# A change to a kernel

A Trainium2 kernel in raw Bass. Each change is traced through the code before it is run; then its result is given, and at the end why.

## The inputs

From the reference program:

~~~python
kernel_name = 'mk_seq_postln_d1_jaxref_r8_3d1f8f'
~~~

The reference program's inputs, by name, type and shape:

~~~text
L0_attn_x: float32 [16, 256, 128]
L0_attn_u_w: float32 [128, 384]
L0_attn_u_b: float32 [384]
L0_attn_v_w: float32 [128, 384]
L0_attn_v_b: float32 [384]
L0_attn_o_w: float32 [384, 128]
L0_attn_o_b: float32 [128]
L0_attn_pos_w: float32 [1, 64]
L0_attn_pos_b: float32 [64]
L0_attn_lw0: float32 [64, 64]
L0_attn_lb0: float32 [64]
L0_attn_lw1: float32 [64, 64]
L0_attn_lb1: float32 [64]
L0_attn_lw2: float32 [64, 64]
L0_attn_lb2: float32 [64]
L0_attn_out_w: float32 [64, 384]
L0_attn_out_b: float32 [384]
L0_ffn_slot_query: float32 [1, 16, 128]
L0_ffn_d_Wq: float32 [128, 128]
L0_ffn_d_Wk: float32 [128, 128]
L0_ffn_d_Wv: float32 [128, 128]
L0_ffn_d_Wo: float32 [128, 128]
L0_ffn_d_bq: float32 [128]
L0_ffn_d_bk: float32 [128]
L0_ffn_d_bv: float32 [128]
L0_ffn_d_bo: float32 [128]
L0_ffn_c_Wq: float32 [128, 128]
L0_ffn_c_Wk: float32 [128, 128]
L0_ffn_c_Wv: float32 [128, 128]
L0_ffn_c_Wo: float32 [128, 128]
L0_ffn_c_bq: float32 [128]
L0_ffn_c_bk: float32 [128]
L0_ffn_c_bv: float32 [128]
L0_ffn_c_bo: float32 [128]
L0_ffn_e_ln_g: float32 [16, 128]
L0_ffn_e_ln_b: float32 [16, 128]
L0_ffn_e_W1: float32 [16, 128, 512]
L0_ffn_e_b1: float32 [16, 512]
L0_ffn_e_Wg: float32 [16, 128, 512]
L0_ffn_e_bg: float32 [16, 512]
L0_ffn_e_W2: float32 [16, 512, 128]
L0_ffn_e_b2: float32 [16, 128]
~~~

## The kernel

This version passes the check below. Parts that the changes do not touch are left out, as marked.

~~~python
from contextlib import ExitStack
import numpy as np
import concourse.bass as bass
from concourse import mybir
F32 = mybir.dt.float32
BF16 = mybir.dt.bfloat16
ALU = mybir.AluOpType
ACT = mybir.ActivationFunctionType
AX = mybir.AxisListType
P = 128
B = 16
N = 256
D = 128
CH = 384
NC = CH // P
R = 64
NF = 256
NQ = NF // P
H = 16
DH = D // H
S = 16
HS = H * S
# ... lines 23 to 27 left out
LN_EPS = 1e-5
RMS_EPS = 1e-8
SCALE = float(1.0 / np.sqrt(DH))
SHARED = 10752
PAIRS = B // 2
W_MAIN = {"u_w": CH, "o_w": NC * D, "u_b": NC}
W_SLOT = {"d_Wq": D, "d_WkT": D, "d_Wv": D, "d_Wo": D, "c_Wq": D, "c_Wk": D, "c_Wv": D, "c_Wo": D,
# ... lines 35 to 41 stand in the diff
    at, out = 0, {}
    for name, width in widths.items():
        out[name] = slice(at, at + width)
        at += width
    return out, at
def later(j, p, k):
    return j + (p + k) // 2, (p + k) % 2
def build(nc, xT, x, v_w, w_main, w_slot, w_const, w_pos, w_lin, rows, dft_t, dft_f, dft_i, experts, bias_1, bias_g, out):
# ... lines 50 to 53 left out
    pos_at, pos_n = columns(W_POS)
    with ctx:
        def sb(name, shape, dt=F32):
            return ctx.enter_context(nc.sbuf_tensor(name, shape, dt))
        def sem(name):
            return ctx.enter_context(nc.semaphore(name))
        shared = sb("shared", [P, SHARED])
        top = [0]
        def phase():
            top[0] = 0
        def part_of(shape):
            n = int(np.prod(shape))
            v = shared[:, top[0]:top[0] + n]
            top[0] += n
            assert top[0] <= SHARED
            if len(shape) == 1:
                return v
            names = "abcd"[:len(shape)]
            return v.rearrange(f"p ({' '.join(names)}) -> p {' '.join(names)}",
                               **dict(zip(names[1:], shape[1:])))
        vw_sb = sb("vw_sb", [P, CH])
# ... lines 75 to 81 stand in the diff
        exp_sb = sb("exp_sb", [P, H, 3 * FF])
        def main(name):
            return main_sb[:, main_at[name]]
# ... lines 85 to 88 left out
        def pos(name):
            return pos_sb[:, pos_at[name]]
        ident = const("ident")
        minus_half = sb("minus_half", [P, 2])
        plus_half = sb("plus_half", [P, 2])
        ve_sb = sb("ve_sb", [P, 2])
        ones_bf = sb("ones_bf", [P, P], BF16)
        row_parts = sb("row_parts", [P, ROWS], BF16)
# ... lines 97 to 113 stand in the diff
        ri = part_of([NQ, CH])
        ir = part_of([NQ, CH])
        Y_r = part_of([NQ, CH])
        Y_i = part_of([NQ, CH])
        odd_sb = part_of([NC, P])
        y_sb = part_of([NC, 2, P])
        g_sb = part_of([NC, 2, P])
        res_sb = sb("res_sb", [P, 2, D])
        st_sb = sb("st_sb", [P, 2, 6])
        mv_sb = sb("mv_sb", [P, 2, 2])
        rstd_sb = sb("rstd_sb", [P, 2])
        x1_sb = sb("x1_sb", [P, 2, 2, D])
        x1T_sb = sb("x1T_sb", [P, 2, N])
        v2_sb = sb("v2_sb", [P, 2, 2, D])
# ... lines 128 to 134 stand in the diff
        row_lo = odd_sb.rearrange("p c n -> p (c n)")[0:3, 0:ROWS // 2].bitcast(BF16)
        row_res = rr[0:3, :, :].rearrange("p a b -> p (a b)")[:, 0:ROWS]
        row_res2 = ii[0:3, :, :].rearrange("p a b -> p (a b)")[:, 0:ROWS]
        row_sum = ri[0:3, :, :].rearrange("p a b -> p (a b)")[:, 0:ROWS]
        row_sum2 = ir[0:3, :, :].rearrange("p a b -> p (a b)")[:, 0:ROWS]
# ... lines 140 to 143 left out
        x1_in = sb("x1_in", [P, 2, N])
# ... lines 145 to 147 left out
        dA = sb("dA", [P, HS])
        dc = sb("dc", [P, 2])
# ... lines 150 to 172 left out
        top[0] = SHARED - 2 * GROUPS * FF
# ... lines 174 to 181 left out
        ckT = sb("ckT", [P, B, S])
        cvT = sb("cvT", [P, B, S])
        phase()
        kb = part_of([2, H, S])
        vb = part_of([2, H, S])
        cqT = part_of([2, N])
        vo = part_of([2, 2, D])
# ... lines 189 to 199 stand in the diff
        l_vw, l_pos, l_const, l_rows, l_lin = sem("l_vw"), sem("l_pos"), sem("l_const"), sem("l_rows"), sem("l_lin")
        l_main, l_slot, l_t, l_f, l_i, l_x = (sem("l_main"), sem("l_slot"), sem("l_t"), sem("l_f"), sem("l_i"),
                                             [sem("l_x0"), sem("l_x1")])
        l_v2 = [sem("l_v20"), sem("l_v21")]
        l_x1 = [sem("l_x10"), sem("l_x11")]
        l_exp = [sem("l_exp0"), sem("l_exp1")]
        st_x1 = [sem("st_x10"), sem("st_x11")]
        st_x1T = [sem("st_x1T0"), sem("st_x1T1")]
        st_v2 = [sem("st_v20"), sem("st_v21")]
        st_out = [sem("st_out0"), sem("st_out1")]
        s_ones, s_rowstep, s_rows = sem("s_ones"), sem("s_rowstep"), sem("s_rows")
        s_pchain, s_pact, s_ptr, s_pactT, s_plin = (sem("s_pchain"), sem("s_pact"), sem("s_ptr"), sem("s_pactT"),
                                                    sem("s_plin"))
        s_coef, s_Aps, s_A = sem("s_coef"), sem("s_Aps"), sem("s_A")
        s_pms, s_prms, s_half = sem("s_pms"), sem("s_prms"), sem("s_half")
        s_seen = sem("s_seen")
        s_ve, c_ve, e_ve, e_rstd = sem("s_ve"), sem("c_ve"), sem("e_ve"), sem("e_rstd")
        s_dq, s_dqb, s_dA, s_prep, s_pchain2 = sem("s_dq"), sem("s_dqb"), sem("s_dA"), sem("s_prep"), sem("s_pchain2")
        s_vps, s_v, s_sum, s_diff = sem("s_vps"), sem("s_v"), sem("s_sum"), sem("s_diff")
        s_fwd, s_prod, s_Y = sem("s_fwd"), sem("s_prod"), sem("s_Y")
        s_ups, s_u, s_inv, s_odd, s_y, s_g = (sem("s_ups"), sem("s_u"), sem("s_inv"), sem("s_odd"), sem("s_y"),
                                              sem("s_g"))
        s_ops, s_res, s_bn, s_mv, s_rstd, s_x1 = (sem("s_ops"), sem("s_res"), sem("s_bn"), sem("s_mv"),
                                                  sem("s_rstd"), sem("s_x1"))
        s_xtps, s_x1T, s_v2ps, s_v2 = sem("s_xtps"), sem("s_x1T"), sem("s_v2ps"), sem("s_v2")
        d_sps, d_max, d_mc, d_nb, d_p, d_tps, d_pT = (sem("d_sps"), sem("d_max"), sem("d_mc"), sem("d_nb"),
                                                      sem("d_p"), sem("d_tps"), sem("d_pT"))
        d_rec, d_zps, d_z, d_ops, d_o = sem("d_rec"), sem("d_zps"), sem("d_z"), sem("d_ops"), sem("d_o")
# ... lines 228 to 234 stand in the diff
                                                              sem("c_bn"), sem("c_mv"), sem("c_rstd"), sem("c_y"))
        def wait(eng, semaphore, n):
            if isinstance(n, int) and n <= 0:
                return
            eng.wait_ge(semaphore, n)
        def steps(eng, step, before, after, first, last):
            def one(t):
                step(t // 2, t % 2, lambda k: 0 <= t + k < B)
            lo = before // 2
            hi = (B - after) // 2
            for t in range(first, 2 * lo):
                one(t)
            with eng.Fori(lo, hi) as j:
                step(j, 0, lambda k: True)
                step(j, 1, lambda k: True)
            for t in range(2 * hi, last):
                one(t)
        block = ctx.enter_context(nc.Block())
# ... lines 253 to 263 stand in the diff
            sp.dma_start(main_sb[:, :], w_main).then_inc(l_main, 16)
            sp.dma_start(dft_i_sb[:, :, :, :], dft_i).then_inc(l_i, 16)
            sp.dma_start(slot_sb[:, :], w_slot).then_inc(l_slot, 16)
            def step(j, p, has):
                t = 2 * j + p
                ja, pa = later(j, p, -2)
                jb, pb = later(j, p, -1)
                if has(0):
                    wait(sp, l_exp[p], 16 * j)
                    sp.dma_start(exp_sb[:, bass.ds(t, 1), :].rearrange("p a f -> p (a f)"),
                                 experts[bass.ds(t, 1), :, :].rearrange("a p f -> p (a f)")).then_inc(l_exp[p], 16)
                if has(0):
                    wait(sp, s_res, t - 1)
# ... lines 277 to 289 left out
                if has(-1):
                    jb, pb = later(j, p, -1)
                    sp.wait_ge(s_x1, t)
                    sp.dma_start(x1_out[bass.ds(2 * jb + pb, 1), :, :].rearrange("a p n -> p (a n)"),
                                 x1_sb[:, pb, :, :].rearrange("p h d -> p (h d)")).then_inc(st_x1[pb], 16)
            steps(sp, step, 4, 2, 0, B + 2)
            for p in range(2):
                sp.wait_ge(st_v2[p], 16 * PAIRS)
                sp.wait_ge(st_x1[p], 16 * PAIRS)
            sp.dma_start(eb1, bias_1).then_inc(l_bias[0], 16)
            sp.dma_start(ebg, bias_g).then_inc(l_bias[1], 16)
            def values(j, p, has):
                t = 2 * j + p
                wait(sp, d_zps, t - 1)
                sp.dma_start(v2_in[:, p, :], v2_out[bass.ds(t, 1), :, :].rearrange("a p n -> p (a n)")
                             ).then_inc(l_v2[p], 16)
# ... lines 306 to 321 stand in the diff
        def _(pe):
            mm = nc.tensor.matmul
            def project_v(j, p, before):
                for h in range(2):
# ... lines 326 to 328 left out
                    mm(bank[h][:, 0:CH], ones_bf[:, :], row_parts[:, ROW_V:ROW_V + CH],
                       start=False, stop=True).then_inc(s_vps, 1)
            pe.wait_ge(l_const, 16)
            pe.wait_ge(l_lin, 16)
            for layer in range(4):
# ... lines 334 to 349 stand in the diff
                    for c in range(2):
                        last = mm(bank[4][:, HS + c:HS + c + 1], blocks[:, c * P:(c + 1) * P], slot("d_bk"),
                                  start=True, stop=True)
                    last.then_inc(s_dA, 1)
                pe.wait_ge(s_pactT, layer + 1)
                w = lin_sb[:, layer * R:(layer + 1) * R] if layer < 3 else lin_sb[:, 3 * R:3 * R + CH]
                for c in range(2):
                    o = bank[5 + c][:, 0:R] if layer < 3 else bank[5 + c][:, 0:CH]
# ... lines 358 to 367 stand in the diff
            def step(j, p, has):
# ... lines 369 to 375 stand in the diff
                    pe.wait_ge(s_sum, t + 1)
                    for q in range(NQ):
                        final = mm(bank[4 + q][:, 0:CH], dft_f_sb[:, 0, q * P:(q + 1) * P], vs_sb[:, p, :],
# ... lines 379 to 385 left out
                if has(-2):
                    _, pa = later(j, p, -2)
                    pe.wait_ge(s_x1, t - 1)
                    wait(pe, s_v2, t - 2)
                    for h in range(2):
                        final = nc.tensor.transpose(bank[1][:, h * P:(h + 1) * P], x1_sb[:, pa, h, :], ident)
                    final.then_inc(s_xtps, 1)
# ... lines 393 to 398 stand in the diff
                if has(0):
                    if isinstance(t, int) and t == 0:
                        pe.wait_ge(l_main, 16)
# ... lines 402 to 406 left out
                if has(-1):
                    pe.wait_ge(s_g, t)
                    if has(1):
                        pe.wait_ge(s_v, 2 * t + 4)
                    wait(pe, s_res, t - 1)
# ... lines 412 to 417 left out
                if has(-2):
                    _, pa = later(j, p, -2)
# ... lines 420 to 541 left out
            def queries(j, p):
                t = 2 * j + p
                wait(pe, c_q, t)
                mm(bank[0][:, 0:N], slot("c_Wq"), x1T_all[:, bass.ds(t, 1), :].rearrange("p a n -> p (a n)"),
                   start=True, stop=True).then_inc(c_qps, 1)
# ... lines 547 to 589 stand in the diff
                pass
            def v_of(j, p):
                t = 2 * j + p
                for h in range(2):
# ... lines 594 to 597 left out
                    nc.scalar.activation(v_sb[:, h, :], bank[h][:, 0:CH], ACT.Silu).then_inc(s_v, 1)
            v_of(0, 0)
            def step(j, p, has):
# ... lines 601 to 606 left out
                if has(-2):
                    ja, pa = later(j, p, -2)
# ... lines 609 to 622 left out
                if has(-2):
                    ja, pa = later(j, p, -2)
# ... lines 625 to 629 left out
            def weights(j, p):
# ... lines 631 to 634 left out
                for c in range(2):
                    nc.scalar.activation(dP[:, p, c, :], bank[p][:, c * N:(c + 1) * N], ACT.Exp,
                                         bias=dnb[:, p, c:c + 1], scale=SCALE,
# ... lines 638 to 653 left out
            for g in range(GROUPS + 1):
                if g < GROUPS:
                    silus(g)
                if g >= 1:
                    act.wait_ge(e_tr, g)
                    wait(act, e_y, g - 2)
                    nc.scalar.activation(eugT[:, (g - 1) % 2, :], bank[6 + (g - 1) % 2][:, :],
                                         ACT.Copy).then_inc(e_ugT, 1)
            def q_out(j, p):
                t = 2 * j + p
                act.wait_ge(c_qps, t + 1)
                wait(act, c_sps, t - 1)
                nc.scalar.activation(cqT[:, p, :], bank[0][:, 0:N], ACT.Identity, bias=slot("c_bq")).then_inc(c_q, 1)
# ... lines 667 to 692 stand in the diff
            nc.gpsimd.memset(ones_bf[:, :], 1.0).then_inc(s_ones, 1)
            nc.gpsimd.memset(plus_half[:, :], 0.5).then_inc(s_half, 1)
            nc.gpsimd.memset(minus_half[:, :], -0.5).then_inc(s_half, 1)
            nc.gpsimd.memset(eh[:, :, :], 0.0).then_inc(e_zero, 1)
            nc.gpsimd.memset(ones_f[:, :], 1.0).then_inc(e_zero, 1)
# ... lines 698 to 704 stand in the diff
                wait(pool, s_fwd, 2 * (t - 2) + 1)
                tt(vs_sb[:, p, :], v_sb[:, 0, :], v_sb[:, 1, :], ALU.add).then_inc(s_sum, 1)
            sums(0, 0)
            def step(j, p, has):
                t = 2 * j + p
                if has(-1):
                    _, pb = later(j, p, -1)
# ... lines 712 to 714 left out
                    tt(g_sb[:, :, :, :].rearrange("p c h n -> p c (h n)"),
                       y_sb[:, :, :, :].rearrange("p c h n -> p c (h n)"), u_sb[:, pb, :, :],
                       ALU.mult).then_inc(s_g, 1)
                if has(0):
                    wait(pool, s_inv, t)
                    pool.wait_ge(s_prod, 4 * t + 3)
                    tt(Y_r[:, :, :], rr[:, :, :], ii[:, :, :], ALU.subtract).then_inc(s_Y, 1)
                    pool.wait_ge(s_prod, 4 * t + 4)
                    tt(Y_i[:, :, :], ri[:, :, :], ir[:, :, :], ALU.add).then_inc(s_Y, 1)
                if has(1):
                    sums(*later(j, p, 1))
                if has(-1):
                    pool.wait_ge(s_ve, t)
                    tt(rstd_sb[:, :], ve_sb[:, :], minus_half[:, :], ALU.pow).then_inc(s_rstd, 1)
            steps(pool, step, 4, 2, 0, B + 1)
            pool.wait_ge(e_ve, 1)
# ... lines 731 to 832 stand in the diff
                last.then_inc(s_stats, 1)
# ... lines 834 to 843 stand in the diff
                    last = ts(dst[:, h, :], src[:, h, :], mv_sb[:, h, 0:1], rstd_sb[:, h:h + 1], ALU.subtract,
                              ALU.mult)
                last.then_inc(s_dst, 1)
            def difference(j, p):
                t = 2 * j + p
                dve.wait_ge(s_v, 2 * t + 2)
                wait(dve, s_fwd, 2 * (t - 1))
                tt(vd_sb[:, p, :], v_sb[:, 0, :], v_sb[:, 1, :], ALU.subtract).then_inc(s_diff, 1)
            difference(0, 0)
            def unfold(t):
# ... lines 854 to 856 left out
                tt(y_sb[:, :, 0, :], even, odd_sb[:, :, :], ALU.add).then_inc(s_y, 1)
                tt(y_sb[:, :, 1, :], even, odd_sb[:, :, :], ALU.subtract).then_inc(s_y, 1)
            def step(j, p, has):
                t = 2 * j + p
                if has(-2):
                    ja, pa = later(j, p, -2)
# ... lines 863 to 867 left out
                if has(0):
                    wait(dve, s_Y, 2 * t)
                    for n, (o, b, a) in enumerate(((rr, 4, A_r), (ir, 4, A_i), (ii, 6, A_i), (ri, 6, A_r))):
                        dve.wait_ge(s_fwd, 2 * t + 1 + n // 2)
                        for q in range(NQ):
                            last = tt(o[:, q, :], bank[b + q][:, 0:CH], a[:, q, :], ALU.mult)
                        last.then_inc(s_prod, 1)
                if has(1):
                    difference(*later(j, p, 1))
                if has(-1):
                    jb, pb = later(j, p, -1)
                    dve.wait_ge(l_x[pb], 16 * (jb + 1))
                    wait(dve, s_x1, t - 1)
# ... lines 881 to 887 stand in the diff
                dve.wait_ge(d_sps, t + 1)
                wait(dve, d_p, 2 * (t - 1))
                nc.vector.tensor_reduce(dmax[:, p, :], bank[p][:, :].rearrange("p (c n) -> p c n", c=2), AX.X,
                                        ALU.max).then_inc(d_max, 1)
                dve.wait_ge(d_max, t + 1)
                tt(dmc[:, p, :], dmax[:, p, :], dc[:, :], ALU.add).then_inc(d_mc, 1)
                dve.wait_ge(d_mc, t + 1)
                stt(dnb[:, p, :], dmc[:, p, :], -SCALE, dcs[:, :], ALU.mult, ALU.add).then_inc(d_nb, 1)
            bias(0, 0)
            bias(0, 1)
            def dispatch(j, p, has):
# ... lines 899 to 905 left out
                if has(-1):
                    _, pb = later(j, p, -1)
# ... lines 908 to 913 left out
                if has(-2):
                    ja, pa = later(j, p, -2)
# ... lines 916 to 964 left out
            elink(tt(ey[:, :, :], eo[:, :, :], rows_of, ALU.add))
            elink(tt(eo2[:, :, :], ey[:, :, :], bcast(slot("b2T")), ALU.add))
            dve.wait_ge(e_pe, 6)
            elink(ts(ckT[:, :, :].rearrange("p b s -> p (b s)"), bank[0][:, 0:S * B], slot("c_bk"), None, ALU.add))
            elink(ts(cvT[:, :, :].rearrange("p b s -> p (b s)"), bank[0][:, S * B:2 * S * B], slot("c_bv"), None,
# ... lines 970 to 975 stand in the diff
                    nc.vector.tensor_reduce(cmax[:, p, :], s, AX.X, ALU.max).then_inc(c_max, 1)
                    dve.wait_ge(c_max, t + 1)
# ... lines 978 to 1002 stand in the diff
    t = np.arange(N)
    dft_f = np.stack([np.cos(np.outer(centre, theta)), -np.sin(np.outer(centre, theta))], 1)
    dft_t = np.stack([np.cos(np.outer(t, theta)), -np.sin(np.outer(t, theta))], 1).reshape(2, P, 2, NF)
    dft_i = np.stack([np.cos(np.outer(theta, centre)), -np.sin(np.outer(theta, centre))], 1) / NF
    row = np.arange(P)
# ... lines 1008 to 1012 left out
    decay = np.float32(0.99) ** t.astype(np.float32)
    f = lambda a: np.ascontiguousarray(a, dtype=np.float32)
    return dict(dft_f=f(dft_f), dft_t=f(dft_t.transpose(1, 0, 2, 3)),
                dft_i=f(dft_i.reshape(NQ, P, 2, P).transpose(1, 0, 2, 3)), const=f(const),
                index=f(t.reshape(2, P).T), decay=f(decay.reshape(2, P).T), part=f(row[:, None] == np.arange(3)))
def kernel(**inputs):
# ... lines 1019 to 1021 left out
    cat = lambda *parts: np.ascontiguousarray(np.concatenate(parts, 1))
# ... lines 1023 to 1025 left out
    arrays = {
# ... lines 1027 to 1029 left out
        "w_main": cat(a["attn_u_w"], a["attn_o_w"].reshape(NC, P, D).transpose(1, 0, 2).reshape(P, NC * D),
                      col(a["attn_u_b"])),
        "w_slot": cat(a["ffn_d_Wq"], a["ffn_d_Wk"].T, a["ffn_d_Wv"], a["ffn_d_Wo"], a["ffn_c_Wq"], a["ffn_c_Wk"],
                      a["ffn_c_Wv"], a["ffn_c_Wo"], a["ffn_slot_query"][0].T, col(a["ffn_d_bq"]), col(a["ffn_d_bk"]),
                      col(a["ffn_d_bv"]), col(a["ffn_d_bo"]), col(a["ffn_c_bq"]), col(a["ffn_c_bk"]),
# ... lines 1035 to 1044 stand in the diff
                                   a["ffn_e_W2"].reshape(H, NFC, P, D).transpose(0, 2, 1, 3).reshape(H, P, FF)], 2),
        "bias_1": np.broadcast_to(a["ffn_e_b1"].reshape(GROUPS, EG, 1, FF).transpose(1, 2, 0, 3),
                                  (EG, ROW, GROUPS, FF)).reshape(P, GROUPS, FF),
        "bias_g": np.broadcast_to(a["ffn_e_bg"].reshape(GROUPS, EG, 1, FF).transpose(1, 2, 0, 3),
# ... lines 1049 to 1058 left out
~~~

## The check

Each version is built for the chip and then run in the instruction-level simulator with its race detector on. The run must end, and the outputs must be finite and agree with the reference within bounds. A version can fail by a data race, a semaphore race, a deadlock, NaN or inf, wrong values, a read of memory that it has not written, or a refusal by the build. The simulator fills memory that was never written with NaN and refuses most reads of bytes that still belong to an earlier tile.

## Change 1, to the kernel above

~~~diff
--- before.py
+++ after.py
@@ -35,7 +35,7 @@
           "slotT": S, "d_bq": 1, "d_bk": 1, "d_bv": 1, "d_bo": 1, "c_bq": 1, "c_bk": 1, "c_bv": 1,
           "ln_gT": S, "ln_bT": S, "b2T": S}
 W_CONST = {"ident": P, "mean": P, "headmask": HS, "diagmask": 2 * D, "pick": S}
-W_POS = {"pos_w": R, "pos_b": R, "index": 2, "decay": 2, "part": 3}
+W_POS = {"pos_w": R, "pos_b": R, "index": 2, "decay": 2, "part": 3, "lin_b": 3 * R, "out_b": CH}
 ROW_V, ROW_O, ROW_C = 0, CH, CH + D
 ROWS = CH + 2 * D
 def columns(widths):
@@ -75,7 +75,6 @@
         main_sb = sb("main_sb", [P, main_n])
         slot_sb = sb("slot_sb", [P, slot_n])
         const_sb = sb("const_sb", [P, const_n])
-        pos_sb = sb("pos_sb", [P, pos_n])
         rows_sb = sb("rows_sb", [3, ROWS])
         dft_f_sb = sb("dft_f_sb", [P, 2, NF])
         dft_i_sb = sb("dft_i_sb", [P, NQ, 2, P])
@@ -97,17 +96,21 @@
         ph = sb("ph", [P, 2, R])
         psq = sb("psq", [P, 2, R])
         pss = sb("pss", [P, 2])
-        prms = sb("prms", [P, 3, 2])
+        prms = sb("prms", [P, 2])
+        pss2 = sb("pss2", [P, 2])
         pact = sb("pact", [P, 2, R])
-        pactT = sb("pactT", [R + 1, 2, P])
+        pactT = sb("pactT", [R, 2, P])
+        prec = sb("prec", [P, 2])
+        prd = sb("prd", [P, 2])
         A_r = sb("A_r", [P, NQ, CH])
         A_i = sb("A_i", [P, NQ, CH])
         phase()
         xT_sb = sb("xT_sb", [P, 2, N])
         x_sb = sb("x_sb", [P, 2, N])
         v_sb = part_of([2, CH])
-        vs_sb = part_of([2, CH])
-        vd_sb = part_of([2, CH])
+        vsd_sb = part_of([2, 2, CH])
+        vs_sb = vsd_sb[:, :, 0, :]
+        vd_sb = vsd_sb[:, :, 1, :]
         u_sb = part_of([2, NC, N])
         rr = part_of([NQ, CH])
         ii = part_of([NQ, CH])
@@ -128,7 +131,9 @@
         flat_u = u_sb.rearrange("p a c n -> p (a c n)")
         dft_t_sb = flat_u[:, 0:4 * NF].rearrange("p (a b n) -> p a b n", a=2, b=2)
         coef = Y_r
-        lin_sb = y_sb.rearrange("p c h n -> p (c h n)")[0:R + 1, 0:3 * R + CH]
+        pos_sb = vsd_sb[:, 1, :, :].rearrange("p a c -> p (a c)")[:, 0:pos_n]
+        pbd = Y_i
+        lin_sb = y_sb.rearrange("p c h n -> p (c h n)")[0:R, 0:3 * R + CH]
         flat_g = g_sb.rearrange("p c h n -> p (c h n)")
         row_hi = flat_g[0:3, 0:ROWS // 2].bitcast(BF16)
         row_mid = flat_g[0:3, ROWS // 2:ROWS].bitcast(BF16)
@@ -189,11 +194,15 @@
         cmax = sb("cmax", [P, 2, 2 * H])
         cs = part_of([2, 2 * H, S])
         ce = part_of([2, 2 * H, S])
+        cmv = sb("cmv", [P, 2, 2, 2])
+        cve = sb("cve", [P, 2, 2])
+        crstd = sb("crstd", [P, 2, 2])
+        cnb = sb("cnb", [P, 2, 2])
         csum = sb("csum", [P, 2, 2 * H])
         crec = sb("crec", [P, 2, 2 * H])
         cp = part_of([2, 2, HS])
         cPT = part_of([2, 2, N])
-        cres = part_of([2, D])
+        cres = part_of([2, 2, D])
         y_out = part_of([2, 2, D])
         bank = [ctx.enter_context(nc.psum_tensor(f"bank{i}", [P, 512], F32)) for i in range(8)]
         l_xT = [sem("l_xT0"), sem("l_xT1")]
@@ -228,7 +237,8 @@
         e_pe, e_chain, e_in, e_act, e_ug = sem("e_pe"), sem("e_chain"), sem("e_in"), sem("e_act"), sem("e_ug")
         e_up, e_tr, e_ugT, e_y, e_zero = sem("e_up"), sem("e_tr"), sem("e_ugT"), sem("e_y"), sem("e_zero")
         l_bias = [sem("l_bias1"), sem("l_biasg")]
-        c_blk, c_qps, c_q, c_vops, c_vo = sem("c_blk"), sem("c_qps"), sem("c_q"), sem("c_vops"), sem("c_vo")
+        c_kb, c_vb, c_nb = sem("c_kb"), sem("c_vb"), sem("c_nb")
+        c_qps, c_q, c_vops, c_vo = sem("c_qps"), sem("c_q"), sem("c_vops"), sem("c_vo")
         c_sps, c_max, c_sub, c_exp, c_sum, c_rec, c_p = (sem("c_sps"), sem("c_max"), sem("c_sub"), sem("c_exp"),
                                                          sem("c_sum"), sem("c_rec"), sem("c_p"))
         c_tps, c_pT, c_ops, c_res, c_bn, c_mv, c_rstd, c_y = (sem("c_tps"), sem("c_pT"), sem("c_ops"), sem("c_res"),
@@ -253,11 +263,11 @@
         @block.sync
         def _(sp):
             sp.dma_start(pos_sb[:, :], w_pos).then_inc(l_pos, 16)
+            sp.dma_start(const_sb[:, :], w_const).then_inc(l_const, 16)
+            sp.dma_start(lin_sb[:, :], w_lin).then_inc(l_lin, 16)
+            sp.dma_start(rows_sb[:, :], rows).then_inc(l_rows, 16)
             sp.dma_start(xT_sb[:, 0, :], xT[0]).then_inc(l_xT[0], 16)
             sp.dma_start(vw_sb[:, :], v_w).then_inc(l_vw, 16)
-            sp.dma_start(rows_sb[:, :], rows).then_inc(l_rows, 16)
-            sp.dma_start(const_sb[:, :], w_const).then_inc(l_const, 16)
-            sp.dma_start(lin_sb[:, :], w_lin).then_inc(l_lin, 16)
             sp.dma_start(xT_sb[:, 1, :], xT[1]).then_inc(l_xT[1], 16)
             sp.dma_start(dft_t_sb[:, :, :, :], dft_t).then_inc(l_t, 16)
             sp.dma_start(dft_f_sb[:, :, :], dft_f).then_inc(l_f, 16)
@@ -306,16 +316,15 @@
             steps(sp, values, 4, 0, 0, B)
             def residuals(j, p, has):
                 t = 2 * j + p
+                if has(-4):
+                    sp.wait_ge(c_y, t - 3)
+                    sp.dma_start(out[bass.ds(t - 4, 1), :, :].rearrange("a p n -> p (a n)"),
+                                 y_out[:, p, :, :].rearrange("p h d -> p (h d)")).then_inc(st_out[p], 16)
                 if has(0):
                     wait(sp, c_res, t - 1)
                     sp.dma_start(x1_in[:, p, :], x1_out[bass.ds(t, 1), :, :].rearrange("a p n -> p (a n)")
                                  ).then_inc(l_x1[p], 16)
-                if has(-2):
-                    ja, pa = later(j, p, -2)
-                    sp.wait_ge(c_y, t - 1)
-                    sp.dma_start(out[bass.ds(2 * ja + pa, 1), :, :].rearrange("a p n -> p (a n)"),
-                                 y_out[:, pa, :, :].rearrange("p h d -> p (h d)")).then_inc(st_out[pa], 16)
-            steps(sp, residuals, 4, 0, 0, B + 2)
+            steps(sp, residuals, 6, 0, 0, B + 4)
             for p in range(2):
                 sp.wait_ge(st_out[p], 16 * PAIRS)
         @block.tensor
@@ -334,16 +343,16 @@
                 pe.wait_ge(s_pact, layer + 1)
                 for c in range(2):
                     nc.tensor.transpose(bank[7][0:R, c * P:(c + 1) * P], pact[:, c, :], ident).then_inc(s_ptr, 1)
-                if layer == 0:
+                if layer == 1:
                     pe.wait_ge(l_xT[0], 16)
                     pe.wait_ge(l_vw, 16)
                     pe.wait_ge(s_rows, 1)
                     pe.wait_ge(s_ones, 1)
                     project_v(0, 0, 0)
-                if layer == 1:
+                if layer == 2:
                     pe.wait_ge(l_slot, 16)
                     mm(bank[4][:, 0:S], slot("d_Wq"), slot("slotT"), start=True, stop=True).then_inc(s_dq, 1)
-                if layer == 2:
+                if layer == 3:
                     pe.wait_ge(s_dqb, 1)
                     blocks = dq_blocks[:, :, :].rearrange("p h s -> p (h s)")
                     mm(bank[4][:, 0:HS], slot("d_WkT"), blocks, start=True, stop=True)
@@ -358,10 +367,10 @@
                     mm(o, pactT[:, c, :], w, start=True, stop=True).then_inc(s_plin, 1)
             pe.wait_ge(s_coef, 2)
             pe.wait_ge(l_t, 16)
-            pe.wait_ge(s_prep, 1)
+            pe.wait_ge(s_v, 2)
             for part in range(2):
                 for q in range(NQ):
-                    o = bank[4 + 2 * part + q][:, 0:CH]
+                    o = bank[2 * part + q][:, 0:CH]
                     mm(o, dft_t_sb[:, 0, part, q * P:(q + 1) * P], coef[:, 0, :], start=True, stop=False)
                     mm(o, dft_t_sb[:, 1, part, q * P:(q + 1) * P], coef[:, 1, :], start=False,
                        stop=True).then_inc(s_Aps, 1)
@@ -369,7 +378,7 @@
                 t = 2 * j + p
                 if has(0):
                     if isinstance(t, int) and t == 0:
-                        pe.wait_ge(s_A, 4)
+                        pe.wait_ge(s_prep, 1)
                         pe.wait_ge(l_f, 16)
                     else:
                         pe.wait_ge(s_prod, 4 * t)
@@ -393,6 +402,8 @@
                 if has(1):
                     jn, pn = later(j, p, 1)
                     pe.wait_ge(l_xT[pn], 16 * (jn + 1))
+                    if isinstance(t, int) and t == 0:
+                        pe.wait_ge(s_A, 4)
                     pe.wait_ge(s_v, 2 * t + 2)
                     wait(pe, s_res, t - 1)
                     project_v(jn, pn, t - 1)
@@ -547,43 +558,43 @@
             queries(0, 0)
             def combine(j, p, has):
                 t = 2 * j + p
-                if has(0):
-                    pe.wait_ge(c_blk, 2 * t + 2)
-                    wait(pe, c_vo, t)
+                if has(1):
+                    queries(*later(j, p, 1))
+                if has(0):
+                    pe.wait_ge(c_q, t + 1)
+                    pe.wait_ge(c_kb, t + 1)
+                    wait(pe, c_sub, t - 1)
+                    for h in range(2):
+                        final = mm(bank[2 + p][:, h * HS:(h + 1) * HS], cqT[:, p, h * P:(h + 1) * P],
+                                   kb[:, p, :, :].rearrange("p h s -> p (h s)"), start=True, stop=True)
+                    final.then_inc(c_sps, 1)
+                if has(-2):
+                    pe.wait_ge(c_p, t - 1)
+                    wait(pe, c_pT, t - 3)
+                    for c in range(2):
+                        for h in range(2):
+                            final = nc.tensor.transpose(bank[4 + p][:, c * N + h * P:c * N + (h + 1) * P],
+                                                        cp[:, p, h, c * P:(c + 1) * P], ident)
+                    final.then_inc(c_tps, 1)
+                    pe.wait_ge(c_vb, t - 1)
+                    wait(pe, c_vo, t - 2)
                     for c in range(2):
                         final = mm(bank[1][:, c * D:(c + 1) * D],
                                    vb[:, p, :, :].rearrange("p h s -> p (h s)")[:, c * P:(c + 1) * P],
                                    slot("c_Wo"), start=True, stop=True)
                     final.then_inc(c_vops, 1)
-                    pe.wait_ge(c_q, t + 1)
-                    wait(pe, c_sub, t - 1)
+                if has(-3):
+                    _, pc = later(j, p, -3)
+                    pe.wait_ge(c_pT, t - 2)
+                    pe.wait_ge(c_vo, t - 2)
+                    wait(pe, c_res, t - 4)
                     for h in range(2):
-                        final = mm(bank[2 + p][:, h * HS:(h + 1) * HS], cqT[:, p, h * P:(h + 1) * P],
-                                   kb[:, p, :, :].rearrange("p h s -> p (h s)"), start=True, stop=True)
-                    final.then_inc(c_sps, 1)
-                if has(1):
-                    queries(*later(j, p, 1))
-                if has(-1):
-                    _, pb = later(j, p, -1)
-                    pe.wait_ge(c_p, t)
-                    wait(pe, c_pT, t - 2)
-                    for c in range(2):
-                        for h in range(2):
-                            final = nc.tensor.transpose(bank[4 + pb][:, c * N + h * P:c * N + (h + 1) * P],
-                                                        cp[:, pb, h, c * P:(c + 1) * P], ident)
-                    final.then_inc(c_tps, 1)
-                if has(-2):
-                    _, pa = later(j, p, -2)
-                    pe.wait_ge(c_pT, t - 1)
-                    pe.wait_ge(c_vo, t - 1)
-                    wait(pe, c_res, t - 3)
-                    for h in range(2):
-                        o = bank[6 + pa][:, h * D:(h + 1) * D]
+                        o = bank[6 + pc][:, h * D:(h + 1) * D]
                         for c in range(2):
-                            mm(o, cPT[:, pa, c, h * P:(h + 1) * P], vo[:, pa, c, :], start=(c == 0), stop=False)
+                            mm(o, cPT[:, pc, c, h * P:(h + 1) * P], vo[:, pc, c, :], start=(c == 0), stop=False)
                         final = mm(o, ones_bf[:, :], row_parts[:, ROW_C:ROW_C + D], start=False, stop=True)
                     final.then_inc(c_ops, 1)
-            steps(pe, combine, 4, 2, 0, B + 2)
+            steps(pe, combine, 6, 2, 0, B + 3)
         @block.scalar
         def _(act):
             def silu_v():
@@ -667,26 +678,30 @@
             q_out(0, 0)
             def combine(j, p, has):
                 t = 2 * j + p
-                if has(0):
-                    act.wait_ge(c_vops, t + 1)
-                    wait(act, c_ops, t - 1)
+                if has(-4):
+                    act.wait_ge(c_nb, t - 3)
+                    wait(act, st_out[p], 16 * (j - 2))
+                    for h in range(2):
+                        final = nc.scalar.activation(y_out[:, p, h, :], cres[:, p, h, :], ACT.Identity,
+                                                     bias=cnb[:, p, h:h + 1], scale=crstd[:, p, h:h + 1])
+                    final.then_inc(c_y, 1)
+                if has(1):
+                    q_out(*later(j, p, 1))
+                if has(-2):
+                    act.wait_ge(c_tps, t - 1)
+                    wait(act, c_ops, t - 3)
+                    nc.scalar.activation(cPT[:, p, :, :].rearrange("p c n -> p (c n)"), bank[4 + p][:, :],
+                                         ACT.Copy).then_inc(c_pT, 1)
+                    act.wait_ge(c_vops, t - 1)
                     nc.scalar.activation(vo[:, p, :, :].rearrange("p c d -> p (c d)"), bank[1][:, 0:2 * D],
                                          ACT.Copy).then_inc(c_vo, 1)
-                if has(1):
-                    q_out(*later(j, p, 1))
                 if has(0):
                     act.wait_ge(c_sub, t + 1)
                     wait(act, c_p, t - 1)
                     nc.scalar.activation(ce[:, p, :, :].rearrange("p h s -> p (h s)"),
                                          cs[:, p, :, :].rearrange("p h s -> p (h s)"), ACT.Exp,
                                          scale=SCALE).then_inc(c_exp, 1)
-                if has(-1):
-                    _, pb = later(j, p, -1)
-                    act.wait_ge(c_tps, t)
-                    wait(act, c_ops, t - 2)
-                    nc.scalar.activation(cPT[:, pb, :, :].rearrange("p c n -> p (c n)"), bank[4 + pb][:, :],
-                                         ACT.Copy).then_inc(c_pT, 1)
-            steps(act, combine, 4, 2, 0, B + 1)
+            steps(act, combine, 6, 2, 0, B + 4)
         @block.gpsimd
         def _(pool):
             tt = nc.gpsimd.tensor_tensor
@@ -698,7 +713,7 @@
             pool.wait_ge(s_half, 2)
             for layer in range(4):
                 pool.wait_ge(s_pms, layer + 1)
-                tt(prms[:, 1, :], prms[:, 0, :], plus_half[:, :], ALU.pow).then_inc(s_prms, 1)
+                tt(pss2[:, :], pss[:, :], plus_half[:, :], ALU.pow).then_inc(s_prms, 1)
             def sums(j, p):
                 t = 2 * j + p
                 pool.wait_ge(s_v, 2 * t + 2)
@@ -731,102 +746,102 @@
             tt(erstd[:, :], eve[:, :], minus_half[:, :], ALU.pow).then_inc(e_rstd, 1)
             mask = const("headmask").rearrange("p (h s) -> p h s", h=H)
             pool.wait_ge(e_chain, 13)
-            def blocks(j, p):
+            def keys(j, p):
                 t = 2 * j + p
                 wait(pool, c_sps, t - 1)
-                tt(kb[:, p, :, :], ckT[:, bass.ds(t, 1), :].to_broadcast([P, H, S]), mask, ALU.mult).then_inc(c_blk, 1)
-                wait(pool, c_vops, t - 1)
-                tt(vb[:, p, :, :], cvT[:, bass.ds(t, 1), :].to_broadcast([P, H, S]), mask, ALU.mult).then_inc(c_blk, 1)
-            blocks(0, 0)
+                tt(kb[:, p, :, :], ckT[:, bass.ds(t, 1), :].to_broadcast([P, H, S]), mask, ALU.mult).then_inc(c_kb, 1)
+            keys(0, 0)
             def combine(j, p, has):
                 t = 2 * j + p
                 if has(1):
-                    blocks(*later(j, p, 1))
-                if has(-2):
-                    pool.wait_ge(c_ve, t - 1)
-                    tt(rstd_sb[:, :], ve_sb[:, :], minus_half[:, :], ALU.pow).then_inc(c_rstd, 1)
-                if has(0):
-                    pool.wait_ge(c_rec, t + 1)
-                    wait(pool, c_tps, t - 1)
-                    tt(cp[:, p, :, :].rearrange("p h (g s) -> p (h g) s", s=S), ce[:, p, :, :],
-                       crec[:, p, :].unsqueeze(2).to_broadcast([P, 2 * H, S]), ALU.mult).then_inc(c_p, 1)
-            steps(pool, combine, 4, 2, 0, B + 2)
+                    keys(*later(j, p, 1))
+                if has(-1):
+                    jb, pb = later(j, p, -1)
+                    wait(pool, c_vops, t - 2)
+                    tt(vb[:, pb, :, :], cvT[:, bass.ds(2 * jb + pb, 1), :].to_broadcast([P, H, S]), mask,
+                       ALU.mult).then_inc(c_vb, 1)
+                    pool.wait_ge(c_rec, t)
+                    wait(pool, c_tps, t - 2)
+                    tt(cp[:, pb, :, :].rearrange("p h (g s) -> p (h g) s", s=S), ce[:, pb, :, :],
+                       crec[:, pb, :].unsqueeze(2).to_broadcast([P, 2 * H, S]), ALU.mult).then_inc(c_p, 1)
+                if has(-3):
+                    _, pc = later(j, p, -3)
+                    pool.wait_ge(c_ve, t - 2)
+                    wait(pool, c_y, t - 4)
+                    tt(crstd[:, pc, :], cve[:, pc, :], minus_half[:, :], ALU.pow).then_inc(c_rstd, 1)
+            steps(pool, combine, 6, 2, 0, B + 3)
         @block.vector
         def _(dve):
             tt = nc.vector.tensor_tensor
             ts = nc.vector.tensor_scalar
             stt = nc.vector.scalar_tensor_tensor
             copy = nc.vector.tensor_copy
-            nc.vector.memset(row_parts[:, :], 0.0).then_inc(s_rowstep, 1)
-            nc.vector.memset(pactT[R:R + 1, :, :], 1.0).then_inc(s_rowstep, 1)
-            dve.wait_ge(l_rows, 16)
-            dve.wait_ge(l_pos, 16)
-            copy(row_hi[:, :], rows_sb[:, :]).then_inc(s_rowstep, 1)
-            dve.wait_ge(s_rowstep, 3)
-            tt(row_res, rows_sb[:, :], row_hi[:, :], ALU.subtract).then_inc(s_rowstep, 1)
-            dve.wait_ge(s_rowstep, 4)
-            copy(row_mid[:, :], row_res).then_inc(s_rowstep, 1)
-            dve.wait_ge(s_rowstep, 5)
-            tt(row_res2, row_res, row_mid[:, :], ALU.subtract).then_inc(s_rowstep, 1)
-            dve.wait_ge(s_rowstep, 6)
-            copy(row_lo[:, :], row_res2).then_inc(s_rowstep, 1)
-            part = pos("part")[0:3, :]
-            ts(row_sum, row_hi[:, :], part[:, 0:1], None, ALU.mult).then_inc(s_rowstep, 1)
-            dve.wait_ge(s_rowstep, 8)
-            stt(row_sum2, row_mid[:, :], part[:, 1:2], row_sum, ALU.mult,
-                ALU.add).then_inc(s_rowstep, 1)
-            dve.wait_ge(s_rowstep, 9)
-            stt(row_parts[0:3, :], row_lo[:, :], part[:, 2:3], row_sum2, ALU.mult, ALU.add).then_inc(s_rows, 1)
             chain = [0]
             def link(ins):
                 chain[0] += 1
                 ins.then_inc(s_pchain, 1)
                 dve.wait_ge(s_pchain, chain[0])
+            def split_rows():
+                link(nc.vector.memset(row_parts[:, :], 0.0))
+                dve.wait_ge(l_rows, 16)
+                link(copy(row_hi[:, :], rows_sb[:, :]))
+                link(tt(row_res, rows_sb[:, :], row_hi[:, :], ALU.subtract))
+                link(copy(row_mid[:, :], row_res))
+                link(tt(row_res2, row_res, row_mid[:, :], ALU.subtract))
+                copy(row_lo[:, :], row_res2)
+                part = pos("part")[0:3, :]
+                link(ts(row_sum, row_hi[:, :], part[:, 0:1], None, ALU.mult))
+                link(stt(row_sum2, row_mid[:, :], part[:, 1:2], row_sum, ALU.mult, ALU.add))
+                stt(row_parts[0:3, :], row_lo[:, :], part[:, 2:3], row_sum2, ALU.mult, ALU.add).then_inc(s_rows, 1)
+            dve.wait_ge(l_pos, 16)
             for c in range(2):
                 first = stt(ph[:, c, :], pos("pos_w"), pos("index")[:, c:c + 1], pos("pos_b"), ALU.mult, ALU.add)
-                if c == 1:
-                    link(first)
+            link(first)
             for layer in range(4):
+                wait(dve, s_ptr, 2 * layer)
+                ts(pact[:, :, :], ph[:, :, :], 0.0, None, ALU.max).then_inc(s_pact, 1)
                 link(tt(psq[:, :, :], ph[:, :, :], ph[:, :, :], ALU.mult))
-                link(nc.vector.tensor_reduce(pss[:, :], psq[:, :, :], AX.X, ALU.add))
-                ts(prms[:, 0, :], pss[:, :], 1.0 / R, None, ALU.mult).then_inc(s_pms, 1)
+                nc.vector.tensor_reduce(pss[:, :], psq[:, :, :], AX.X, ALU.add).then_inc(s_pms, 1)
+                wait(dve, s_plin, 2 * layer)
+                dve.wait_ge(s_ptr, 2 * layer + 2)
+                copy(pactT[:, :, :].rearrange("p c n -> p (c n)"), bank[7][0:R, 0:2 * P]).then_inc(s_pactT, 1)
                 dve.wait_ge(s_prms, layer + 1)
-                link(ts(prms[:, 2, :], prms[:, 1, :], RMS_EPS, None, ALU.add))
-                link(nc.vector.reciprocal(pss[:, :], prms[:, 2, :]))
-                wait(dve, s_ptr, 2 * layer)
-                for c in range(2):
-                    last = ts(pact[:, c, :], ph[:, c, :], pss[:, c:c + 1], 0.0, ALU.mult, ALU.max)
-                last.then_inc(s_pact, 1)
-                dve.wait_ge(s_ptr, 2 * layer + 2)
-                wait(dve, s_plin, 2 * layer)
-                copy(pactT[0:R, :, :].rearrange("p c n -> p (c n)"), bank[7][0:R, 0:2 * P]).then_inc(s_pactT, 1)
+                link(ts(prms[:, :], pss2[:, :], R ** -0.5, RMS_EPS, ALU.mult, ALU.add))
+                link(nc.vector.reciprocal(prec[:, :], prms[:, :]))
+                if layer == 0:
+                    split_rows()
                 if layer == 1:
+                    for c in range(2):
+                        ts(pbd[:, c, :], pos("out_b"), pos("decay")[:, c:c + 1], None, ALU.mult)
+                if layer == 2:
                     dve.wait_ge(s_dq, 1)
                     link(ts(dqT[:, :], bank[4][:, 0:S], slot("d_bq"), None, ALU.add))
                     tt(dq_blocks[:, :, :], dqT[:, :].unsqueeze(1).to_broadcast([P, H, S]),
                        const("headmask").rearrange("p (h s) -> p h s", h=H), ALU.mult).then_inc(s_dqb, 1)
-                if layer == 2:
-                    dve.wait_ge(s_dA, 1)
-                    copy(dA[:, :], bank[4][:, 0:HS])
-                    copy(dc[:, :], bank[4][:, HS:HS + 2]).then_inc(s_prep, 1)
+                if layer == 3:
+                    link(tt(prd[:, :], prec[:, :], pos("decay"), ALU.mult))
                 dve.wait_ge(s_plin, 2 * layer + 2)
                 for c in range(2):
                     if layer < 3:
-                        last = copy(ph[:, c, :], bank[5 + c][:, 0:R])
+                        last = stt(ph[:, c, :], bank[5 + c][:, 0:R], prec[:, c:c + 1],
+                                   pos("lin_b")[:, layer * R:(layer + 1) * R], ALU.mult, ALU.add)
                         if c == 1:
                             link(last)
                     else:
-                        ts(coef[:, c, :], bank[5 + c][:, 0:CH], pos("decay")[:, c:c + 1], None,
-                           ALU.mult).then_inc(s_coef, 1)
+                        stt(coef[:, c, :], bank[5 + c][:, 0:CH], prd[:, c:c + 1], pbd[:, c, :], ALU.mult,
+                            ALU.add).then_inc(s_coef, 1)
+            dve.wait_ge(s_dA, 1)
+            copy(dA[:, :], bank[4][:, 0:HS])
+            copy(dc[:, :], bank[4][:, HS:HS + 2]).then_inc(s_prep, 1)
             dve.wait_ge(s_prep, 1)
             ts(dcs[:, :], dc[:, :], SCALE, None, ALU.mult)
             ts(slot_b[:, :], slot("slotT"), slot("d_bo"), None, ALU.add)
             for part in range(2):
                 for q in range(NQ):
                     dve.wait_ge(s_Aps, 2 * part + q + 1)
-                    copy((A_r, A_i)[part][:, q, :], bank[4 + 2 * part + q][:, 0:CH]).then_inc(s_A, 1)
+                    copy((A_r, A_i)[part][:, q, :], bank[2 * part + q][:, 0:CH]).then_inc(s_A, 1)
             dve.wait_ge(s_A, 4)
-            def statistics(src, n, s_src, s_stats, s_mean, s_eps):
+            def statistics(src, mv, ve, n, s_src, s_stats, s_mean, s_eps):
                 dve.wait_ge(s_src, n + 1)
                 for h in range(2):
                     last = nc.vector.bn_stats(st_sb[:, h, :], src[:, h, :])
@@ -834,10 +849,10 @@
                 dve.wait_ge(s_stats, n + 1)
                 dve.sem_inc(s_seen, 1)
                 for h in range(2):
-                    last = nc.vector.bn_aggr(mv_sb[:, h, :], st_sb[:, h, :])
+                    last = nc.vector.bn_aggr(mv[:, h, :], st_sb[:, h, :])
                 last.then_inc(s_mean, 1)
                 dve.wait_ge(s_mean, n + 1)
-                ts(ve_sb[:, :], mv_sb[:, :, 1], LN_EPS, None, ALU.add).then_inc(s_eps, 1)
+                ts(ve, mv[:, :, 1], LN_EPS, None, ALU.add).then_inc(s_eps, 1)
             def normalise(src, dst, n, s_inverse, s_dst):
                 dve.wait_ge(s_inverse, n + 1)
                 for h in range(2):
@@ -881,7 +896,7 @@
                     dve.wait_ge(s_ops, t)
                     tt(res_sb[:, :, :].rearrange("p h d -> p (h d)"), bank[0][:, 0:2 * D],
                        x_sb[:, pb, :], ALU.add).then_inc(s_res, 1)
-                    statistics(res_sb, t - 1, s_res, s_bn, s_mv, s_ve)
+                    statistics(res_sb, mv_sb, ve_sb[:, :], t - 1, s_res, s_bn, s_mv, s_ve)
             steps(dve, step, 4, 2, 0, B + 2)
             def bias(j, p):
                 t = 2 * j + p
@@ -970,6 +985,9 @@
                      ALU.add))
             def combine(j, p, has):
                 t = 2 * j + p
+                if has(-4):
+                    dve.wait_ge(c_rstd, t - 3)
+                    stt(cnb[:, p, :], cmv[:, p, :, 0], -1.0, crstd[:, p, :], ALU.mult, ALU.mult).then_inc(c_nb, 1)
                 if has(0):
                     dve.wait_ge(c_sps, t + 1)
                     s = bank[2 + p][:, :].rearrange("p (h s) -> p h s", s=S)
@@ -978,25 +996,22 @@
                     wait(dve, c_exp, t - 1)
                     tt(cs[:, p, :, :], s, cmax[:, p, :].unsqueeze(2).to_broadcast([P, 2 * H, S]),
                        ALU.subtract).then_inc(c_sub, 1)
-                if has(-2):
-                    ja, pa = later(j, p, -2)
-                    dve.wait_ge(c_ops, t - 1)
-                    dve.wait_ge(l_x1[pa], 16 * (ja + 1))
-                    wait(dve, c_y, t - 2)
-                    tt(cres[:, :, :].rearrange("p h d -> p (h d)"), bank[6 + pa][:, 0:2 * D],
-                       x1_in[:, pa, :], ALU.add).then_inc(c_res, 1)
-                    wait(dve, st_out[pa], 16 * ja)
-                    statistics(cres, t - 2, c_res, c_bn, c_mv, c_ve)
-                if has(0):
-                    dve.wait_ge(c_exp, t + 1)
-                    wait(dve, c_p, t - 1)
-                    nc.vector.tensor_reduce(csum[:, p, :], ce[:, p, :, :], AX.X, ALU.add).then_inc(c_sum, 1)
-                    dve.wait_ge(c_sum, t + 1)
-                    nc.vector.reciprocal(crec[:, p, :], csum[:, p, :]).then_inc(c_rec, 1)
-                if has(-2):
-                    _, pa = later(j, p, -2)
-                    normalise(cres, y_out[:, pa, :, :], t - 2, c_rstd, c_y)
-            steps(dve, combine, 4, 2, 0, B + 2)
+                if has(-1):
+                    _, pb = later(j, p, -1)
+                    dve.wait_ge(c_exp, t)
+                    wait(dve, c_p, t - 2)
+                    nc.vector.tensor_reduce(csum[:, pb, :], ce[:, pb, :, :], AX.X, ALU.add).then_inc(c_sum, 1)
+                    dve.wait_ge(c_sum, t)
+                    nc.vector.reciprocal(crec[:, pb, :], csum[:, pb, :]).then_inc(c_rec, 1)
+                if has(-3):
+                    jc, pc = later(j, p, -3)
+                    dve.wait_ge(c_ops, t - 2)
+                    dve.wait_ge(l_x1[pc], 16 * (jc + 1))
+                    wait(dve, c_y, t - 4)
+                    tt(cres[:, pc, :, :].rearrange("p h d -> p (h d)"), bank[6 + pc][:, 0:2 * D],
+                       x1_in[:, pc, :], ALU.add).then_inc(c_res, 1)
+                    statistics(cres[:, pc, :, :], cmv[:, pc, :, :], cve[:, pc, :], t - 3, c_res, c_bn, c_mv, c_ve)
+            steps(dve, combine, 6, 2, 0, B + 4)
 def constants():
     theta = np.pi * (2 * np.arange(NF) + 1) / (2 * NF)
     centre = np.arange(P) - (N - 1) / 2
@@ -1035,10 +1050,10 @@
                       col(a["ffn_c_bv"]), a["ffn_e_ln_g"].T, a["ffn_e_ln_b"].T, a["ffn_e_b2"].T),
         "w_const": c["const"],
         "w_pos": cat(np.broadcast_to(a["attn_pos_w"], (P, R)), np.broadcast_to(a["attn_pos_b"][None], (P, R)),
-                     c["index"], c["decay"], c["part"]),
-        "w_lin": np.concatenate([cat(a["attn_lw0"], a["attn_lw1"], a["attn_lw2"], a["attn_out_w"]),
-                                 cat(a["attn_lb0"][None], a["attn_lb1"][None], a["attn_lb2"][None],
-                                     a["attn_out_b"][None])], 0),
+                     c["index"], c["decay"], c["part"],
+                     *(np.broadcast_to(a["attn_" + k][None], (P, a["attn_" + k].size))
+                       for k in ("lb0", "lb1", "lb2", "out_b"))),
+        "w_lin": cat(a["attn_lw0"], a["attn_lw1"], a["attn_lw2"], a["attn_out_w"]),
         "rows": np.broadcast_to(cat(a["attn_v_b"][None], a["attn_o_b"][None], a["ffn_c_bo"][None]), (3, ROWS)),
         "dft_t": c["dft_t"], "dft_f": c["dft_f"], "dft_i": c["dft_i"],
         "experts": np.concatenate([a["ffn_e_W1"], a["ffn_e_Wg"],
~~~

### Trace

1. Hunks in order.
   - `W_POS` gains `lin_b` (192) and `out_b` (384). The own `pos_sb` tensor goes.
   - `prms` shrinks to [P,2]; `pss2`, `prec`, `prd` are new; `pactT` loses its ones row. `vs_sb`/`vd_sb` become views of `vsd_sb`.
   - `pos_sb` aliases `vsd_sb[:,1]`, `pbd` aliases `Y_i`, `lin_sb` has R rows.
   - `cmv`, `cve`, `crstd`, `cnb` are new; `cres` is doubled. `c_blk` splits into `c_kb`, `c_vb`; `c_nb` is new.
   - SP: load order; `residuals` stores item t-4.
   - PE: side jobs move one layer later; A goes to banks 0-3; `s_prep` and `s_A` waits move; `combine` is re-staged.
   - ACT: `y_out` moves here. Pool: `pss2`, `keys`, `vb`, `crstd`.
   - DVE: `split_rows`, deferred RMS scale, `statistics` parameters, `combine`.
   - Host: biases move from `w_lin` to `w_pos`.

2. Sizes. pos_n = 64+64+2+2+3+192+384 = 711, against 2*384 = 768 words in `vsd_sb[:,1]`. `lin_sb` needs 576 of y_sb's 768. The combine phase sums to 512*4 + 1024*4 + 512 + 512 = 7168 ≤ 10752. The attention phase keeps 10368 words. Separate SBUF loses 135 words and gains about 24, so it does not grow.

3. Does anything overwrite `pos_sb` while it is in use? Slot 0 of `vsd_sb` is disjoint from slot 1. Slot 1 of `vs_sb` is first written by `sums(0,1)`, behind `s_v` ≥ 4. Those increments need `project_v(0,1)`, which PE issues after `pe.wait_ge(s_A, 4)`. DVE raises `s_A` after its last pos read, the `decay` input of `prd`. `difference(0,1)` is later on DVE itself. That wait closes it. The first reads follow `dve.wait_ge(l_pos, 16)`; `part` is read later still.

4. Arithmetic of the deferred scale. Before: relu(ph/(rms+eps)) @ w + b. After: `pact` = relu(ph), then `stt(..., prec[:, c:c+1], lin_b)`. The factor is positive and belongs to the row, and output partitions of bank 5+c are the same rows, so it commutes. `pss2` = sqrt(sum), times `R ** -0.5`, plus RMS_EPS, is the same denominator. Layer 3 gives x*prec*decay + out_b*decay, the former product. Host order lb0, lb1, lb2, out_b matches the slices.

5. Chain hazards, layer L. `ph` is linked on c=1, which follows c=0 on the same FIFO. `pact` waits `s_ptr` ≥ 2L. `psq` is linked before the reduce. Pool reads `pss` behind `s_pms` ≥ L+1, and DVE reads `pss2` behind `s_prms` ≥ L+1, linking that read before the next `s_pms`. `pactT` waits `s_plin` ≥ 2L and `s_ptr` ≥ 2L+2. `prec` and `prd` are linked. `pbd` is written in layer 1 without a link, but many later linked DVE instructions finish before its layer-3 read; the Trainium skill describes the VectorE queue as strict FIFO and wants a wait or an intervening op, both present. In `split_rows` the unlinked `row_lo` is followed by two linked ops before it is read.

6. Can the prologue lock up? PE layer 1 waits `s_rows`; DVE gives it inside layer 0, needing only `l_rows` and `s_prms` 1. PE layer 2 raises `s_dq`; DVE layer 2 waits it after `s_ptr` ≥ 6, but PE raises `s_dq` before waiting `s_pactT` 3, already supplied. PE layer 3 waits `s_dqb`, given in DVE layer 2. `s_dA` is raised before layer 3's matmul and DVE waits it after `coef`. No cycle.

7. PSUM in the prologue. A writes banks 0-3. Banks 0 and 1 held v of item 0: `pe.wait_ge(s_v, 2)` follows both ACT reads. Forward products write banks 4-7: bank 4 was last read by the `dA`/`dc` copies, closed by `s_prep`; banks 5, 6 by `s_coef` ≥ 2; bank 7 by `s_pactT` 4. Next use of banks 0, 1 is `project_v(0,1)` behind `s_A` ≥ 4, and the u matmuls of t=0 come later in PE order. DVE multiplies with `A_r` only after its own `s_A` ≥ 4. `dft_t_sb` lies in u_sb, written by ACT after a later PE matmul, and matmuls complete in order.

8. Combine on PE at t=8. Queries(9) wait `c_q` ≥ 9, so ACT has read bank 0 for item 8. Scores 8 wait `c_q` 9, `c_kb` 9 and `c_sub` ≥ 7 (item 6, same bank 2). Transposes of item 6 wait `c_p` ≥ 7 and `c_pT` ≥ 5 (item 4, bank 4). The vo matmul of item 6 waits `c_vb` ≥ 7 and `c_vo` ≥ 6 (item 5, bank 1). Output 5 waits `c_pT` ≥ 6, `c_vo` ≥ 6 and `c_res` ≥ 4 (item 3, bank 7). Each count is exact. Each h group in bank 6+pc finishes before the next starts, so its start does not disturb an open sum.

9. Pool at t=8: `kb` 9 waits `c_sps` ≥ 8 (item 7). `vb` 7 waits `c_vops` ≥ 6 (item 5). `cp` 7 waits `c_rec` ≥ 8 and `c_tps` ≥ 6. `crstd` of item 5 waits `c_ve` ≥ 6 and `c_y` ≥ 4 (item 3). ACT at t=8: `y_out` of item 4 waits `c_nb` ≥ 5 and `st_out[0]` ≥ 32, the stores of items 0 and 2. `cPT`/`vo` of item 6 wait `c_ops` ≥ 5 (item 4). `ce` 8 waits `c_p` ≥ 7, which implies item 6's `csum` too, through `c_rec`.

10. DVE at t=8: `cnb` of item 4 overwrites item 2's. Has ACT read that? Step 7's `wait(dve, c_y, 3)` covers item 2. `crec` 7 waits `c_p` ≥ 6 (item 5). `cres` of item 5 waits `c_y` ≥ 4, so item 3 is out of `cres`, `cmv`, `crstd`. `cve` of item 3 was read by Pool before `c_rstd`, hence before that `c_y`. `cmv` is waited through `c_mv`, and `crstd` through `c_rstd`. -mean*rstd with scale rstd is the former normalisation.

11. SP at t=8: store item 4 from `y_out[:,0]` after `c_y` ≥ 5; load item 8 after `c_res` ≥ 7 (item 6, same slot). DVE takes item 8 at step 11; item 6 is done at step 9. No circle.

12. Deadlock across engines. DVE step t needs Pool t-1 (`c_rstd`), PE t, ACT t-1 and SP t-3. PE t needs ACT t-1, Pool t-1, DVE t-2. ACT t needs DVE t's first and score parts, PE t and the SP store of t-2. That DVE score part needs PE t's scores, which need ACT t-1. PE t's output 3 back needs `c_pT` from ACT t-1. Pool t needs DVE t (`c_rec`, `c_ve`) and PE t-1. All edges fall back or to an earlier part of the same step.

13. Ends. before=6 gives lo=3, so the loops run from t=6, where has(-4) holds. After=2 gives t=6..13 and a tail: PE and Pool to 18 (item 15 at -3), ACT and DVE to 19 (item 15 at -4). SP loops 6..15, then 16..19. At t=0, ACT's `q_out(0,0)` feeds `c_q` 1 and `keys(0,0)` feeds `c_kb` 1. At t=4,5 the `st_out` wait is 0 and skipped; at 6 it is 16.

14. Operands: Pool only touches SBUF, `stt` has one PSUM input, activation takes [P,1] bias and scale. Whether omitted lines order bank 0's first query is unseen; the new query(1) comes after `c_q` ≥ 1 and so after query(0).

15. Weighing: no fault was met. The riskiest new access is `sums(0,1)` over the aliased `pos_sb`, closed by `pe.wait_ge(s_A, 4)` before `project_v`. The forecast is a pass, with the remaining doubt in the omitted lines.

Verdict before the run: it passes the check (chance of passing: 88 in 100).

### Result

The version passed the check.

## Why change 1 passed

A near version was refused by the build:

~~~text
AssertionError: ran out of SBUF while allocating tensor ckT (dt.float32[128, 16, 16]); need 1024B, have 416B (base=228928, top=229344)
  line 1069, in kernel: build(nc, *args)
  line 186, in build: ckT = sb("ckT", [P, B, S])
  line 57, in sb: return ctx.enter_context(nc.sbuf_tensor(name, shape, dt))
~~~

From that version to this one:

~~~diff
--- before.py
+++ after.py
@@ -76,5 +76,4 @@
         slot_sb = sb("slot_sb", [P, slot_n])
         const_sb = sb("const_sb", [P, const_n])
-        pos_sb = sb("pos_sb", [P, pos_n])
         rows_sb = sb("rows_sb", [3, ROWS])
         dft_f_sb = sb("dft_f_sb", [P, 2, NF])
@@ -110,6 +109,7 @@
         x_sb = sb("x_sb", [P, 2, N])
         v_sb = part_of([2, CH])
-        vs_sb = part_of([2, CH])
-        vd_sb = part_of([2, CH])
+        vsd_sb = part_of([2, 2, CH])
+        vs_sb = vsd_sb[:, :, 0, :]
+        vd_sb = vsd_sb[:, :, 1, :]
         u_sb = part_of([2, NC, N])
         rr = part_of([NQ, CH])
@@ -132,4 +132,5 @@
         dft_t_sb = flat_u[:, 0:4 * NF].rearrange("p (a b n) -> p a b n", a=2, b=2)
         coef = Y_r
+        pos_sb = vsd_sb[:, 1, :, :].rearrange("p a c -> p (a c)")[:, 0:pos_n]
         pbd = Y_i
         lin_sb = y_sb.rearrange("p c h n -> p (c h n)")[0:R, 0:3 * R + CH]
~~~

SBUF is the tight place. `W_POS` grows from 135 to 711 words, since `lin_b` adds 192 and `out_b` adds 384. The near version gave that table its own tensor, `pos_sb = sb("pos_sb", [P, pos_n])`, of 2844 B per partition. The message shows the allocator's top at 229344 B, so `ckT` needed 1024 B and found 416. The limit comes from the message and lies 32 B below the 224 KiB (229376 B) per partition in the Trainium skill's SBUF page.

The passing version drops that tensor and lays the table over `vsd_sb[:, 1, :, :]`, whose 2 × 384 = 768 words hold 711. By the printed lines, `ckT`, `cvT`, `cmax`, `csum`, `crec` and the four small `c` tensors need 2896 B, while 416 + 2844 = 3260 B are free (any padding is not shown).

The alias then needs an order. `vs_sb` and `vd_sb` slot 1 are first written for item 1, behind `s_v` of 4. Those increments need `project_v(0,1)`, issued after `pe.wait_ge(s_A, 4)`. DVE raises `s_A` after the `prd` read of `pos("decay")`, its last use of the table. Pairing the two views by slot makes one contiguous block that item 0 does not touch. A version without the `s_A` wait was not run.

On a chip. No chip run of this version is shown, and a pass in the simulator leaves that open.

The trace in hindsight. The forecast was right. Steps 2 and 3 decided it: step 2 found that separate SBUF does not grow, and step 3 that `pe.wait_ge(s_A, 4)` guards the aliased table. Two sentences claim too much, without changing the outcome. Step 6 says that `s_rows` needs only `l_rows` and `s_prms` 1, but DVE also passes `l_pos` and `s_ptr` of 2 first, and PE gives the latter in layer 0. Step 12 says that all edges fall back or stay in the same step, but SP's load of item t waits `c_res` of t-1, that is item t-2, which DVE adds in step t+1. No circle follows, since that DVE step needs only the load of item t-2. Recounted for step 2: 135 words leave with `pos_sb`; the new tensors add 26 and `prms` gives back 4, a net fall of 113 words. The waits at t=8, the loop bounds 6 to 13 and the tails to 18 and 19 also recount correctly. The pass settles for the checker the doubt in step 14 about the left-out lines around bank 0, and the part of step 7 that places the u matmuls later in PE order.

To carry over. When a resident table grows in a kernel near the SBUF limit, add up the tensors allocated outside the shared region in bytes. If the table is instead laid over a working buffer, find the first writer of that exact slot and the wait that puts it after the table's last read.
